# A change to a kernel

A Trainium2 kernel in raw Bass. Each change is traced through the code before it is run; then its result is given, and at the end why.

## The inputs

From the reference program:

~~~python
kernel_name = 'mk_xattn_ffn_d1_seqx_r2_e8bc42'
~~~

The reference program's inputs, by name, type and shape:

~~~text
x: float32 [4, 1024, 512]
ctx_1024: float32 [4, 1024, 512]
mask_BxS2_bf1: bool [4, 1024]
L0_ffn_wqkv: float32 [2, 512, 1536]
L0_ffn_q_scale: float32 [2, 64]
L0_ffn_k_scale: float32 [2, 64]
L0_ffn_wo: float32 [2, 512, 512]
L0_ffn_ln_g: float32 [2, 512]
L0_ffn_ln_b: float32 [2, 512]
L0_ffn_w1: float32 [2, 512, 2730]
L0_ffn_b1: float32 [2, 2730]
L0_ffn_w2: float32 [2, 1365, 512]
L0_ffn_b2: float32 [2, 512]
~~~

## The kernel

This version passes the check below. Parts that the changes do not touch are left out, as marked.

~~~python
import itertools
import numpy as np
import concourse.bass as bass
from concourse import mybir
from concourse.alu_op_type import AluOpType as ALU
F32 = mybir.dt.float32
F32R = mybir.dt.float32r
U8 = mybir.dt.uint8
ACT = mybir.ActivationFunctionType
AX = mybir.AxisListType.X
P = 128
BATCH, SEQ, DIM = 4, 1024, 512
TPB = SEQ // P
TILES = BATCH * TPB
HALF = DIM // 2
KC = DIM // P
# ... lines 17 to 22 left out
SHORT = HID - FULL * P
SPARE = P - SHORT
# ... lines 25 to 35 left out
SUM_AHEAD = 4
# ... lines 37 to 58 left out
    def wait_ge(self, sem, value):
        if value > self.passed.get(id(sem), 0):
            self.passed[id(sem)] = value
            self.engine.wait_ge(sem, value)
class Plan:
    def __init__(self, nc, start):
        self.nc, self.at = nc, start
    def tensor(self, name, shape, dtype=F32):
        size = int(np.prod(shape[1:])) * (1 if dtype == U8 else 4)
        t = self.nc.alloc_sbuf_tensor_at(name, shape, dtype, offset=self.at)
        self.at += (size + 31) // 32 * 32
        return t
    def ring(self, name, n, shape, dtype=F32, tail=""):
        return [self.tensor(f"{name}{i}{tail}", shape, dtype) for i in range(n)]
    def pair(self, name, shape):
        at = self.at
        t = self.tensor(name, shape, F32R)
        raw = self.nc.alloc_sbuf_tensor_at(name + "_raw", shape, F32, offset=at)
        return t, raw
class Mem:
    pass
def rows(t):
    return t // TPB, (t % TPB) * P
def window(t):
    k = t % TPB
    lo, hi = max(k - 1, 0), min(k + 1, TPB - 1)
    return lo, hi, (hi - lo + 1) * P, (lo - (k - 1)) * P
def reach(t):
    k = t % TPB
    w = min(k, 2) + 1
    return k, w, w * P, (k - w + 1) * P
def lap(n, ring, by=16):
    return by * (n // ring + 1)
PAIRS = HEADS // 2
LATE_PAIRS = (1, 2, 3)
PARTS = (2, 0, 1)
PROJECTED = ((0, 12, 20), (20, 30, 36))
def sums_at(s):
# ... lines 97 to 102 stand in the diff
def split_pieces(j):
    return (10, 11) if j == FULL else (j,)
def build(nc, x, ctx, mask, wqkv, q_scale, k_scale, wo, ln_g, ln_b, w1, b1, w2, b2, consts, out):
    S = Sems(nc)
    fixed = Plan(nc, FREE_BASE)
    ident = fixed.tensor("ident", [P, P])
    half_power = fixed.tensor("half_power", [P, 16])
    stats = fixed.tensor("stats", [P, 2, 32])
    small = fixed.tensor("small", [P, 4, 32])
    norm = fixed.tensor("norm", [P, 2, 32])
    phase_base = fixed.at
    bank_pair = nc.alloc_psum_tensor("bank_pair", [P, 2, 512], F32)[:, :, :]
    quad = nc.alloc_psum_tensor("quad", [P, 4, 512], F32)[:, :, :]
    banks = [nc.alloc_psum_tensor(f"bank{i}", [P, 512], F32)[:, :] for i in (0, 5)]
    banks = [banks[0], quad[:, 1, :], quad[:, 2, :], quad[:, 3, :], quad[:, 0, :], banks[1]]
    early_dram = [nc.dram_tensor(f"early{l}", [GROUP * P, DIM], F32).ap() for l in range(DEPTH)]
    x1_dram = nc.dram_tensor("x1_dram", [BATCH, SEQ, DIM], F32).ap()
    stream = [nc.dram_tensor(f"stream{i}", [BATCH, SEQ + 1, DIM], F32).ap() for i in range(2 * DEPTH)]
    plan = Plan(nc, phase_base)
    wqkv_h, wqkv_raw = plan.pair("wqkv_h", [P, KC, QKV])
    wqkv_l = plan.tensor("wqkv_l", [P, KC, QKV], F32R)
    at_wo = plan.at
    wo_h, wo_raw = plan.pair("wo_h", [P, KC, DIM])
    wo_l = plan.tensor("wo_l", [P, KC, DIM], F32R)
    at_late = plan.at
    at_early = at_late + LATE_BYTES
    at_ffn = at_early - FFN_EARLIER
    at_gain = at_ffn - 2 * DIM * 4
    at_out = at_early + EARLY_BYTES
    at_top = at_out + OUT_BYTES
    def attend_weight(part):
        if part == "wo":
            return wo_h[:, :, :], wo_l[:, :, :], wo_raw[:, :, :]
        cols = slice(part * DIM, (part + 1) * DIM)
        return wqkv_h[:, :, cols], wqkv_l[:, :, cols], wqkv_raw[:, :, cols]
    B = Mem()
    plan = Plan(nc, at_late)
    B.ctx_h = plan.tensor("ctx_h", [P, TPB, DIM], F32R)
    B.ctx_l = plan.tensor("ctx_l", [P, TPB, DIM], F32R)
    B.keyT_h = plan.tensor("keyT_h", [P, KC, SEQ], F32R)
    B.keyT_l = plan.tensor("keyT_l", [P, KC, SEQ], F32R)
    B.x_in = plan.ring("x_in", 7, [P, DIM])
    B.total = plan.ring("ctx_total", 1, [P, 2, DIM], F32R)
    B.ones = plan.tensor("ones", [P, P])
    B.one_row = plan.tensor("one_row", [1, P], F32R)
    B.soft = plan.tensor("soft", [P, 8, 8])
    assert plan.at <= at_early
    plan = Plan(nc, at_early)
    B.ctx_in = plan.ring("ctx_in", 3, [P, DIM])
    B.sum_in = plan.ring("sum_in", 2, [P, DIM])
    B.xn = plan.ring("xn", 2, [P, DIM])
    B.queryT = plan.ring("queryT", 2, [P, 2, DIM], F32R)
    assert plan.at >= at_early + ATTEND_FIRST_BYTES
    B.ctx_sum = plan.tensor("ctx_sum", [P, DIM])
    B.outside = plan.tensor("outside", [P, WIN])
    B.key_mask = plan.tensor("key_mask", [1, SEQ], U8)
    B.total += plan.ring("ctx_total_odd", 1, [P, 2, DIM], F32R)
    B.key_put = plan.tensor("key_put", [1, SEQ], F32R)
    B.masked_diag = plan.tensor("masked_diag", [P, P])
    B.even = plan.ring("even", 2, [P, P], F32R)
    B.score = plan.tensor("score", [P, WIN])
    B.prob = plan.ring("prob", 2, [P, WIN])
    B.probT = plan.ring("probT", 2, [P, 2, WIN], F32R)
    B.x1_out = plan.ring("x1_out", 2, [P, DIM])
    B.s_out = plan.ring("s_out", 2, [P, DIM])
    B.moments = plan.tensor("moments", [P, 8, 16])
# ... lines 169 to 264 left out
    def up_bank(m):
        return bank_pair[:, m, :] if m < 2 else banks[2 + (m + 1) % 3]
    def early_bank(t):
        return bank_pair[:, t % 2, :]
# ... lines 269 to 280 left out
    y_banks = [banks[0], bank_pair[:, 0, :], bank_pair[:, 1, :], banks[1]]
# ... lines 282 to 284 left out
    chunks = lambda s: s.rearrange("p (c n) -> p c n", c=KC)
    lower, upper = slice(0, HD), slice(HD, P)
    half_of = (lower, upper)
    def sync_program(e):
        w = Waits(e)
        def load(to, source, sem):
            e.dma_start(to, source).then_inc(sem, 16)
        def load_attend_weights(l):
            if l:
                w.wait_ge(S("down"), GROUP * ((l * GROUPS - 1) * HC + 3))
            wq = wqkv[l].rearrange("(c p) n -> p c n", p=P)
            for order, part in enumerate(PARTS):
                cols = slice(part * DIM, (part + 1) * DIM)
                load(wqkv_raw[:, :, cols], wq[:, :, cols], S("wqkv_in", order))
        def load_out_weights(l):
            if l:
                w.wait_ge(S("down"), GROUP * GROUPS * HC * l)
                w.wait_ge(S("u"), GROUPS * HC * l)
            load(wo_raw[:, :, :], wo[l].rearrange("(c p) n -> p c n", p=P), S("wqkv_in", 3))
        def wait_stored(l, feed, t):
            for i in (t, t - 1) if t else (t,):
                n = l * TILES + i
                if feed == "ffn":
                    w.wait_ge(S("a_store", n % 2), lap(n, 2))
                elif l:
                    w.wait_ge(S("f_store", (n - TILES) % GROUP), lap(n - TILES, GROUP))
                else:
                    w.wait_ge(S("s_store", i % 2), lap(i, 2))
        def load_shifted(to, src, t, sem):
            b, r = rows(t)
            load(to[:, 0:HALF], stream[src][b, 1 + r:1 + r + P, 0:HALF], sem)
            load(to[:, HALF:], stream[src][b, r:r + P, HALF:], sem)
        def band_load(t):
            b, r = rows(t)
            w.wait_ge(S("x1"), t - 6)
            load(B.x_in[t % 7][:, :], x[b, r:r + P, :], S("x_in", t % 7))
            w.wait_ge(S("ctx_turned"), t - 2)
            w.wait_ge(S("ctx_low"), t - 2)
# ... lines 323 to 329 stand in the diff
            load(ident[:, :], consts["ident"], S("ident_in"))
            load(B.outside[:, :], consts["outside"], S("outside_in"))
            for s in range(TILES + 7):
                if s + 1 < TILES:
                    band_load(s + 1)
                if s < TILES and s % TPB == 0:
                    w.wait_ge(S("key_put"), s // TPB)
                    load(B.key_mask[:, :], mask[s // TPB].unsqueeze(0), S("mask_in"))
                for t in sums_at(s + 1):
                    band_load_for_sum(t)
                if s == WEIGHTS_AT - 1:
                    for d in stream:
                        load(d[:, 0, :], consts["zeros"], S("zero_rows"))
# ... lines 343 to 349 stand in the diff
                t = s - 5
                if 0 <= t < TILES:
                    b, r = rows(t)
                    w.wait_ge(S("x1"), t + 1)
                    load(x1_dram[b, r:r + P, :], B.x1_out[t % 2][:, :], S("x1_store", t % 2))
                if s == WEIGHTS_AT:
                    load_attend_weights(0)
                    load_out_weights(0)
                t = s - 6
                if 0 <= t < TILES:
                    b, r = rows(t)
                    w.wait_ge(S("s_normed"), t + 1)
                    load(stream[0][b, 1 + r:1 + r + P, :], B.s_out[t % 2][:, :], S("s_store", t % 2))
        def attend_load(l, t):
            n = l * TILES + t
            w.wait_ge(S("h_turned"), n - 1)
            wait_stored(l, "attend", t)
            load_shifted(attends[l].h_in[n % 2], 2 * l, t, S("s_in", n % 2))
        def start_attend(l):
            A = attends[l]
            if l:
                w.wait_ge(S("down"), GROUP * ((l * GROUPS - 1) * HC + 5))
# ... lines 372 to 378 stand in the diff
            load(A.rope_cos[:, :, :], consts["rope_cos"], S("rope_in"))
            load(A.rope_sin[:, :, :], consts["rope_sin"], S("rope_in"))
            load(A.scales[:, 0:HD], q_scale[l].partition_broadcast(P), S("rope_in"))
            load(A.scales[:, HD:], k_scale[l].partition_broadcast(P), S("rope_in"))
            attend_load(l, 1)
        def attend(l):
            A, base = attends[l], l * TILES
            def load_residual(t):
                n, (b, r) = base + t, rows(t)
                w.wait_ge(S("a_out"), n - 1)
                load(A.res_in[n % 2][:, :], stream[2 * l][b, 1 + r:1 + r + P, :], S("s_res", n % 2))
            def store(t):
                n, (b, r) = base + t, rows(t)
                w.wait_ge(S("a_out"), n + 1)
                load(stream[2 * l + 1][b, 1 + r:1 + r + P, :], A.s_out[n % 2][:, :], S("a_store", n % 2))
            if l:
                w.wait_ge(S("down"), GROUP * GROUPS * HC * l)
                w.wait_ge(S("f_out"), base)
                for i in range(GROUP):
                    w.wait_ge(S("f_store", i), lap(base - GROUP + i, GROUP))
            else:
                w.wait_ge(S("mix"), TILES)
                w.wait_ge(S("x1"), TILES)
            load(A.far[:, :], consts["far"], S("far_in"))
            w.wait_ge(S("ln_normed"), base)
            load(ffns[l].gain[:, :], ln_g[l].partition_broadcast(P), S("gain_in"))
            load(ffns[l].shift[:, :], ln_b[l].partition_broadcast(P), S("gain_in"))
            for s in range(TILES + 3):
                t, tail = s - 2, s - 3
                if 0 <= t < TILES:
                    load_residual(t)
                if s + 2 < TILES and (l == 0 or s):
                    attend_load(l, s + 2)
                i = early_tile(s)
                if i is not None:
                    w.wait_ge(S("norm_sum"), base + s)
                    wait_stored(l, "ffn", i)
                    load_shifted(A.square[:, 0, :], 2 * l + 1, i, S("early_in"))
                    w.wait_ge(S("ln_normed"), base + i + 1)
                    load(early_dram[l][i * P:(i + 1) * P, :], A.square[:, 1, :], S("early_store"))
                for p in range(PAIRS):
# ... lines 420 to 426 left out
                    if (s, p) == (TILES - 6, 0):
                        if l:
                            w.wait_ge(S("down"), GROUP * GROUPS * HC * l)
                        else:
                            w.wait_ge(S("s_normed"), TILES)
                            for k in (0, 1):
                                w.wait_ge(S("x1_store", k), lap(TILES - 2 + k, 2))
                                w.wait_ge(S("s_store", k), lap(TILES - 2 + k, 2))
# ... lines 435 to 465 left out
        def ffn(l):
# ... lines 467 to 472 left out
            def load_residual(t):
                n, (b, r) = base + t, rows(t)
                if n >= GROUP:
                    w.wait_ge(S("f_store", n % GROUP), lap(n - GROUP, GROUP))
# ... lines 477 to 489 left out
            for k in (0, 1):
                w.wait_ge(S("a_store", k), lap(base + TILES - 2 + k, 2))
# ... lines 492 to 534 left out
        for i in range(GROUP):
            w.wait_ge(S("f_store", i), lap(DEPTH * TILES - GROUP + i, GROUP))
    def tensor_program(e):
        w = Waits(e)
        def transposes(bank, source, n, done):
            for i in range(n):
                ins = e.transpose(bank[:, i * P:(i + 1) * P], source[:, i * P:(i + 1) * P], ident[:, :])
            ins.then_inc(done, 1)
        def products(bank, lhs, rhs, first, last):
            e.matmul(bank, lhs[0], rhs[0], start=first, stop=False)
# ... lines 545 to 548 left out
        def band_mix(t):
            lo, hi, n, _ = window(t)
            bank = (banks[5], bank_pair[:, 1, :])[t % 2]
            w.wait_ge(S("probT_low"), t + 1)
            w.wait_ge(S("ctx_low"), t - t % TPB + hi + 1)
            w.wait_ge(S("x1"), t - 1)
            for i in range(n // P):
                products(bank, [B.probT[t % 2][:, h, i * P:(i + 1) * P] for h in (0, 1)],
                         (B.ctx_h[:, lo + i, :], B.ctx_l[:, lo + i, :]), i == 0, False)
            w.wait_ge(S("even"), t + 1)
            w.wait_ge(S("total_low"), t // TPB + 1)
            total = B.total[t // TPB % 2]
            e.matmul(bank, B.even[t % 2][:, :], total[:, 0, :], start=False, stop=False)
            e.matmul(bank, B.even[t % 2][:, :], total[:, 1, :], start=False, stop=True).then_inc(S("mix"), 1)
        def band_turn_probabilities(t):
            w.wait_ge(S("prob"), t + 1)
            w.wait_ge(S("probT_low"), t)
            transposes(banks[4], B.prob[t % 2], window(t)[2] // P, S("probT_turned"))
        def band_turn_query(t):
            w.wait_ge(S("xn_normed"), t + 1)
            w.wait_ge(S("queryT_low"), t)
            transposes(banks[1], B.xn[t % 2], KC, S("x_turned"))
        def band_turn_ctx(t):
            w.wait_ge(S("ctx_in", t % 3), lap(t, 3))
            w.wait_ge(S("keyT_low"), t)
            transposes(banks[0], B.ctx_in[t % 3], KC, S("ctx_turned"))
        def band_scores(t):
            lo, hi, n, _ = window(t)
            bank, keys = banks[2 + t % 2], slice(lo * P, (hi + 1) * P)
            w.wait_ge(S("queryT_low"), t + 1)
            w.wait_ge(S("keyT_low"), t - t % TPB + hi + 1)
            w.wait_ge(S("score_max"), t - 1)
            w.wait_ge(S("ones"), 2)
            w.wait_ge(S("key_put"), t // TPB + 1)
            e.matmul(bank[:, 0:n], B.one_row[:, :], B.key_put[:, keys], start=True, stop=False)
            for c in range(KC):
                ins = products(bank[:, 0:n], [B.queryT[t % 2][:, i, c * P:(c + 1) * P] for i in (0, 1)],
                               (B.keyT_h[:, c, keys], B.keyT_l[:, c, keys]), False, c == KC - 1)
            ins.then_inc(S("scores"), 1)
        def band_total(t):
# ... lines 589 to 597 stand in the diff
            if l:
                w.wait_ge(S("fhT_low"), n)
            else:
                w.wait_ge(S("queryT_low"), TILES)
            transposes(rows_bank(l, 0), attends[l].h_in[n % 2], KC, S("h_turned"))
        def project(l, t, first, last):
            A, base = attends[l], l * TILES
            n = base + t
            for at in range(first, last):
                part, (c, i) = PARTS[at // 12], divmod(at % 12, 3)
                bank = banks[0] if part == 2 else bank_pair[:, part, :]
                if (c, i) == (0, 0):
                    w.wait_ge(S("hT_low"), n + 1)
                    w.wait_ge(S("attend_weight_high"), KC * (4 * l + at // 12 + 1))
                    if part == 2:
                        w.wait_ge(S("v_rows"), n)
                        w.wait_ge(S("a_out"), base + max(0, t - 3))
                        if t == 0:
                            w.wait_ge(S("f_out") if l else S("keyT_low"), base - 3 if l else TILES)
                    else:
                        w.wait_ge(S("with_sin"), 2 * n - 1 + part)
                        if t == 0:
                            w.wait_ge(S("f_out") if l else S("x1") if part else S("total_low"),
                                      base - 2 + part if l else TILES if part else BATCH)
                cols = slice(part * DIM, (part + 1) * DIM)
                ins = e.matmul(bank, A.hT[n % 2][:, i % 2, c * P:(c + 1) * P], (wqkv_l if i == 2 else wqkv_h)[:, c, cols],
                               start=(c, i) == (0, 0), stop=(c, i) == (KC - 1, 2))
                if (c, i) == (KC - 1, 2) and part:
                    ins.then_inc(S("v_projected") if part == 2 else S("qk_projected"), 1)
        def band():
            w.wait_ge(S("ident_in"), 16)
            for s in range(TILES + 7):
                if 0 <= s - 5 < TILES:
                    band_mix(s - 5)
                if 0 <= s - 4 < TILES:
                    band_turn_probabilities(s - 4)
                if 0 <= s - 2 < TILES:
# ... lines 635 to 643 stand in the diff
                if s == TILES + 3:
                    project(0, 0, 0, 12)
        def attend(l):
            A, base = attends[l], l * TILES
            def turn_h(t):
                n = base + t
                w.wait_ge(S("s_in", n % 2), lap(n, 2, 32))
                w.wait_ge(S("hT_low"), n)
                if t == 2 and l:
                    w.wait_ge(S("f_out"), base)
                if t >= 3:
                    w.wait_ge(S("lmax"), 8 * (n - 3) + 4)
                if t >= 4:
                    wait_copied(n - 4, 1, 1)
                transposes(rows_bank(l, t), A.h_in[n % 2], KC, S("h_turned"))
            def turn_q(t):
                n = base + t
                w.wait_ge(S("qk_scaled"), 2 * n + 1)
                w.wait_ge(S("hT_low"), base + min(t + 3, TILES))
                if t >= 1:
                    wait_copied(n - 1, 0, 1)
                transposes(banks[1], A.turned_qk[:, 0, :], KC, S("q_turned"))
            def turn_k(t):
                n = base + t
                w.wait_ge(S("qk_scaled"), 2 * n + 2)
                w.wait_ge(S("kT_low"), n)
                if t >= 1:
                    wait_copied(n - 1, 0, 1)
                else:
                    w.wait_ge(S("u") if l else S("probT_low"), GROUPS * HC * l if l else TILES)
                transposes(banks[4], A.turned_qk[:, 1, :], KC, S("k_turned"))
            def scores(t, d):
                n = base + t
                U = 2 * n + d
                _, _, cols, first = reach(t)
                keys = slice(first, first + cols)
                w.wait_ge(S("qT_low"), n + 1)
                w.wait_ge(S("kT_low"), n + 1)
# ... lines 682 to 684 left out
                for p in (2 * d, 2 * d + 1):
# ... lines 686 to 690 left out
                    for q_part, k_part in ((0, 0), (1, 0), (0, 1)):
                        for i, half in enumerate(half_of):
                            ins = e.matmul(quad[:, pair_banks(p) + i, 0:cols], A.qT[n % 2][half, q_part, p * P:(p + 1) * P],
                                           A.kT[half, k_part, p, keys], start=q_part + k_part == 0, stop=k_part == 1)
                            if k_part:
                                ins.then_inc(S("lscores"), 1)
            def wait_scaled(n, p, i):
                if p not in LATE_PAIRS:
                    w.wait_ge(S("pscaled"), PAIRS * n + p + 1)
                elif i:
# ... lines 701 to 703 left out
            def turn_probabilities(t, d):
# ... lines 705 to 708 left out
                for p in duo(d):
                    for i in (0, 1):
                        wait_scaled(n, p, i)
                        for j in range(tiles):
                            ins = e.transpose(quad[:, pair_banks(p) + i, j * P:(j + 1) * P],
                                              A.prob[p][:, i, j * P:(j + 1) * P], ident[:, :])
                    ins.then_inc(S("lprobT_turned"), 1)
            def mix(t, d):
# ... lines 717 to 722 left out
                for turned, p in enumerate(duo(d)):
                    wait_copied(n, d, turned + 1)
                    for j in range(tiles):
                        for i, half in enumerate(half_of):
                            h = 2 * p + i
                            ins = e.matmul(banks[5][half, p * P:(p + 1) * P],
                                           A.v_rows[:, k - tiles + 1 + j, h * HD:(h + 1) * HD],
                                           A.probT[p % 2][:, i, j * P:(j + 1) * P], start=j == 0, stop=j == tiles - 1)
                    ins.then_inc(S("lmix"), 1)
            def project_out(t, half):
# ... lines 733 to 738 left out
                for c in (2 * half, 2 * half + 1):
                    ins = products(banks[0], [A.oT[:, i, c * P:(c + 1) * P] for i in (0, 1)],
                                   (wo_h[:, c, :], wo_l[:, c, :]), c == 0, c == KC - 1)
                if half:
                    ins.then_inc(S("wo_done"), 1)
# ... lines 744 to 807 left out
        def up(l, g, j, order, first=0, last=KC):
# ... lines 809 to 816 left out
            elif m > 4:
                w.wait_ge(S("u") if (m - 3) % 2 else S("gate"), step + (m - 3) // 2 + 1)
            for c in range(first, last):
# ... lines 820 to 822 left out
                ins = e.matmul(bank[0:n, :], low, hT[:, 0, c, :], start=False, stop=c == KC - 1)
            if last == KC:
                ins.then_inc(S("up_gate") if half else S("up"), 1)
        def ffn(l):
            Fm, base, step = ffns[l], l * TILES, l * GROUPS * HC
            def down(g, j):
# ... lines 829 to 832 left out
                for i in range(GROUP):
# ... lines 834 to 840 left out
                    if stacked(g, j):
# ... lines 842 to 845 left out
                        ins = e.matmul(y_banks[i], uT[0:2 * SHORT - SPARE, 1, rows_of],
                                       Fm.block_l[j][0:2 * SHORT - SPARE, at:at + DIM], start=False, stop=True)
                    else:
                        ins = products(y_banks[i], [uT[0:n, h, rows_of] for h in (0, 1)],
                                       (w2_part(Fm.block_h[j], j), w2_part(Fm.block_l[j], j)), j == 0, j == FULL)
                    ins.then_inc(S("down"), 1)
# ... lines 852 to 873 left out
    def scalar_program(e):
# ... lines 875 to 905 left out
        def band_total(t):
            if t % TPB < TPB - 1:
                return
            b = t // TPB
            w.wait_ge(S("total"), b + 1)
            w.wait_ge(S("mix"), TPB * (b - 1))
            copy(B.total[b % 2][:, 0, :], bank_pair[:, 0, :]).then_inc(S("total_high"), 1)
# ... lines 913 to 921 left out
        def band_turn_ctx(t):
# ... lines 923 to 926 left out
            w.wait_ge(S("ctx_in", t % 3), lap(t, 3))
# ... lines 928 to 930 left out
        def band_put_stream(t):
            w.wait_ge(S("x1_offset"), t + 1)
            if t >= 2:
                w.wait_ge(S("s_store", t % 2), lap(t - 2, 2))
            normalise(B.s_out[t % 2][:, :], B.x1_out[t % 2][:, :], B.moments[:, 4 + t % 4, :]).then_inc(S("s_normed"), 1)
# ... lines 936 to 955 left out
        def band():
# ... lines 957 to 959 left out
            for s in range(TILES + 7):
# ... lines 961 to 975 left out
                if 0 <= s + SUM_AHEAD - 1 < TILES:
                    band_total(s + SUM_AHEAD - 1)
# ... lines 978 to 981 left out
        def attend(l):
# ... lines 983 to 990 left out
            def square(t):
# ... lines 992 to 999 left out
                e.activation(flat(A.square[:, :, :]), flat(bank_pair), ACT.Square).then_inc(S("squared"), 1)
# ... lines 1001 to 1135 left out
    def vector_program(e):
        w = Waits(e)
        settled = itertools.count(1)
        def settle(ins):
            ins.then_inc(S("vector_settled"), 1)
# ... lines 1141 to 1148 left out
                e.tensor_tensor(lo, raw, lo.bitcast(F32), ALU.subtract).then_inc(S("attend_weight_low"), KC)
            else:
                w.wait_ge(S("attend_weight_round"), done + (KC if l else quarter + 1))
                low(lo[:, quarter, :], raw[:, quarter, :], lo[:, quarter, :], S("attend_weight_low"))
        def ffn_split(l, j, third=None):
            for piece in split_pieces(j):
                _, lo, raw = block_piece(l, piece)
                w.wait_ge(S("ffn_weight_round"), (HC + 1) * l + piece + 1)
                if third is None:
                    low(lo, raw, lo, S("ffn_weight_low"))
                else:
                    cols = slice(third * DIM, (third + 1) * DIM)
                    ins = e.tensor_tensor(lo[:, cols], raw[:, cols], lo[:, cols].bitcast(F32), ALU.subtract)
                    if third == 2:
                        ins.then_inc(S("ffn_weight_low"), 1)
        def band_moments(source, st, name, t):
            settle(e.bn_stats(st[:, 0:6], source))
            e.bn_aggr(st[:, 12:14], st[:, 0:6]).then_inc(S(name + "_moments"), 1)
        def band_query_statistics(t):
            w.wait_ge(S("x_in", t % 7), lap(t, 7))
            band_moments(B.x_in[t % 7][:, :], B.moments[:, t % 4, :], "x", t)
        def band_denominators(t):
            sm = B.soft[:, t % 8, :]
            w.wait_ge(S("prob"), t + 1)
            w.wait_ge(S("even"), t + 1)
            settle(e.scalar_tensor_tensor(out=sm[:, 4:5], in0=sm[:, 2:3], scalar=float(SEQ), in1=sm[:, 3:4],
                                          op0=ALU.mult, op1=ALU.add))
            e.reciprocal(sm[:, 5:6], sm[:, 4:5]).then_inc(S("band_rden"), 1)
        def band_total(t):
            if t % TPB < TPB - 1:
                return
            total = B.total[t // TPB % 2]
            w.wait_ge(S("total_high"), t // TPB + 1)
            low(total[:, 1, :], bank_pair[:, 0, :], total[:, 0, :], S("total_low"))
        def band_add_x(t):
            sm, x1 = B.soft[:, t % 8, :], B.x1_out[t % 2]
            w.wait_ge(S("mix"), t + 1)
            w.wait_ge(S("band_rden"), t + 1)
# ... lines 1187 to 1192 stand in the diff
            band_moments(x1[:, :], B.moments[:, 4 + t % 4, :], "x1", t)
        def band_split_probabilities(t):
            n, pt = window(t)[2], B.probT[t % 2]
            w.wait_ge(S("probT_high"), t + 1)
            low(pt[:, 1, 0:n], banks[4][:, 0:n], pt[:, 0, 0:n], S("probT_low"))
        def band_turn_query(t):
            q = B.queryT[t % 2]
            w.wait_ge(S("queryT_high"), t + 1)
            low(q[:, 1, :], banks[1], q[:, 0, :], S("queryT_low"))
        def band_turn_ctx(t):
            cols = slice(t % TPB * P, (t % TPB + 1) * P)
            w.wait_ge(S("keyT_high"), t + 1)
            low(B.keyT_l[:, :, cols], banks[0].rearrange("p (c n) -> p c n", c=KC), B.keyT_h[:, :, cols], S("keyT_low"))
        def band_exponents(t):
            _, _, n, off = window(t)
            w.wait_ge(S("scores"), t + 1)
            w.wait_ge(S("outside_in"), 16)
            w.wait_ge(S("prob"), t)
            e.tensor_tensor_reduce(B.score[:, 0:n], banks[2 + t % 2][:, 0:n], B.outside[:, off:off + n], -BAND_SCALE, -MASKED,
                                   ALU.add, ALU.min, B.soft[:, t % 8, 0:1]).then_inc(S("score_max"), 1)
        def split_first_rows(l):
            n = l * TILES
# ... lines 1215 to 1220 stand in the diff
                    band_query_statistics(s - 1)
                if 0 <= s - 4 < TILES:
                    band_denominators(s - 4)
                if 0 <= s - 5 < TILES:
                    band_add_x(s - 5)
                if s == TILES + 3:
                    split_first_rows(0)
                if 0 <= s - 4 < TILES:
                    band_split_probabilities(s - 4)
                if 0 <= s - 2 < TILES:
                    band_turn_query(s - 2)
                if 0 <= s - 1 < TILES:
                    band_turn_ctx(s - 1)
                if 0 <= s + SUM_AHEAD - 1 < TILES:
                    band_total(s + SUM_AHEAD - 1)
                if 0 <= s - 3 < TILES:
# ... lines 1237 to 1242 stand in the diff
                n = base + t
                h = A.hT[n % 2]
                w.wait_ge(S("hT_high"), n + 1)
                low(h[:, 1, :], rows_bank(l, t), h[:, 0, :], S("hT_low"))
            def divide(t, p):
                n, sm, cols = base + t, small[:, (base + t) % 2, :], reach(t)[2]
                prob = A.prob[p]
                inverse = sm[:, 16 + 2 * p:18 + 2 * p]
                w.wait_ge(S("lprob"), 8 * n + 2 * p + 2)
                e.reciprocal(inverse, sm[:, 8 + 2 * p:10 + 2 * p]).then_inc(S("rden"), 1)
                w.wait_ge(S("rden"), PAIRS * n + p + 1)
                if p in LATE_PAIRS:
                    ins = e.tensor_scalar(prob[:, 1, 0:cols], prob[:, 1, 0:cols], inverse[:, 1:2], None, ALU.mult)
                else:
                    ins = e.tensor_tensor(prob[:, :, 0:cols], prob[:, :, 0:cols],
                                          inverse.unsqueeze(2).to_broadcast([P, 2, cols]), ALU.mult)
                ins.then_inc(S("pscaled"), 1)
            def maximum(t, h):
                n, cols, sm = base + t, reach(t)[2], small[:, (base + t) % 2, :]
                u = 8 * n + h
                w.wait_ge(S("lscores"), u + 1)
                w.wait_ge(S("lprobT_turned"), 2 * (2 * n + h // 4 - 1))
                w.wait_ge(S("far_in"), 16 * (l + 1))
                e.tensor_tensor_reduce(A.prob[h // 2][:, h % 2, 0:cols], quad[:, pair_banks(h // 2) + h % 2, 0:cols],
                                       A.far[:, WIN - cols:], 1.0, BIG, ALU.add, ALU.min, sm[:, h:h + 1]).then_inc(S("lmax"), 1)
            def split_q(t):
                n = base + t
                q = A.qT[n % 2]
                w.wait_ge(S("qT_high"), n + 1)
                low(q[:, 1, :], banks[1], q[:, 0, :], S("qT_low"))
            def split_k(t):
                n, cols = base + t, slice(t % TPB * P, (t % TPB + 1) * P)
                w.wait_ge(S("kT_high"), n + 1)
                low(A.kT[:, 1, :, cols], chunks(banks[4]), A.kT[:, 0, :, cols], S("kT_low"))
            def norm_sum(t):
                n = base + t
                w.wait_ge(S("squared"), n + 1)
                e.tensor_reduce(norm[:, n % 2, 0:16], heads16(A.square[:, :, :]), AX, ALU.add).then_inc(S("norm_sum"), 1)
            def rope(t, part, to, table, name):
# ... lines 1282 to 1286 left out
                e.tensor_tensor(by_head(to[:, part, :]), by_head(bank_pair[:, part, :]),
                                cols.unsqueeze(1).to_broadcast([P, HEADS, HD]), ALU.mult).then_inc(S(name), 1)
# ... lines 1289 to 1292 left out
            def add_residual(t):
                n = base + t
                w.wait_ge(S("wo_done"), n + 1)
                w.wait_ge(S("s_res", n % 2), lap(n, 2))
                if n >= 2:
                    w.wait_ge(S("a_store", n % 2), lap(n - 2, 2))
                e.tensor_tensor(A.s_out[n % 2][:, :], banks[0], A.res_in[n % 2][:, :], ALU.add).then_inc(S("a_out"), 1)
# ... lines 1300 to 1349 left out
        def early_centre(l, t):
# ... lines 1351 to 1357 left out
            settle(e.scalar_tensor_tensor(out=square[:, 1, :], in0=square[:, 0, :], scalar=st[:, 12:13], in1=ffns[l].gain[:, :],
                                          op0=ALU.subtract, op1=ALU.mult))
        def early_scale(l, t):
            h = attends[l].square[:, 1, :]
            w.wait_ge(S("ln_rstd"), l * TILES + t + 1)
            e.scalar_tensor_tensor(out=h, in0=h, scalar=stats[:, t % 2, 15:16], in1=ffns[l].shift[:, :], op0=ALU.mult,
                                   op1=ALU.add).then_inc(S("ln_normed"), 1)
# ... lines 1365 to 1370 left out
        def normalise(l, t):
# ... lines 1372 to 1376 left out
            settle(e.scalar_tensor_tensor(out=h, in0=Fm.h_in[n % 2][:, :], scalar=st[:, 12:13], in1=Fm.gain[:, :],
                                          op0=ALU.subtract, op1=ALU.mult))
            w.wait_ge(S("ln_rstd"), n + 1)
            e.scalar_tensor_tensor(out=h, in0=h, scalar=st[:, 15:16], in1=Fm.shift[:, :], op0=ALU.mult,
                                   op1=ALU.add).then_inc(S("ln_normed"), 1)
# ... lines 1382 to 1386 left out
        def make_u(l, g, j):
# ... lines 1388 to 1391 left out
            e.scalar_tensor_tensor(out=Fm.u[q % 2][0:n, :], in0=up_bank(2 * (g * HC + j) + 1)[0:n, :],
                                   scalar=Fm.bias1[0:n, 0, j:j + 1], in1=Fm.gate[q % 2][0:n, :], op0=ALU.add,
                                   op1=ALU.mult).then_inc(S("u"), 1)
# ... lines 1395 to 1399 left out
        def ffn(l):
            Fm, base, step = ffns[l], l * TILES, l * GROUPS * HC
            def finish_group(g):
                for i in range(GROUP):
                    n = base + g * GROUP + i
                    res = (Fm.res_last if is_last(l, g * GROUP + i) else Fm.res[n % GROUP])[:, :]
                    w.wait_ge(S("res_x1") if l == DEPTH - 1 else S("res_bias"), g * GROUP + i + 1 if l == DEPTH - 1 else n + 1)
                    w.wait_ge(S("down"), GROUP * (step + g * HC + FULL) + i + 1)
                    e.tensor_tensor(res, y_banks[i], res, ALU.add).then_inc(S("f_out"), 1)
            for g in range(GROUPS):
                for j in range(HC):
                    if (g, j) > (0, 0):
                        make_u(l, g, j)
                    split_u(l, g, j)
                    if (g, j) == (0, 0):
                        ffn_split(l, 3)
                    if g == 0 and 4 <= j + 2 < HC:
                        ffn_split(l, j + 2)
                    if g and j == 1:
                        finish_group(g - 1)
                    if g + 1 < GROUPS and j in (1, 3, 5, 7):
                        moments(l, (g + 1) * GROUP + j // 2)
                        normalise(l, (g + 1) * GROUP + j // 2)
                    if g + 1 < GROUPS and j in (3, 5, 7, 9):
                        split_normalised(l, (g + 1) * GROUP + (j - 3) // 2, banks[5])
                    if l + 1 < DEPTH and g == GROUPS - 1 and j in (5, 7, 9):
                        attend_split(l + 1, (j - 5) // 2)
            if l + 1 < DEPTH:
                split_first_rows(l + 1)
            finish_group(GROUPS - 1)
        band()
        for l in range(DEPTH):
            attend(l)
            ffn(l)
    def pool_program(e):
        w = Waits(e)
        settled = itertools.count(1)
        def settle(ins):
            ins.then_inc(S("pool_settled"), 1)
            w.wait_ge(S("pool_settled"), next(settled))
        def band_add_to_sum(t):
            w.wait_ge(S("sum_in", t % 2), lap(t, 2))
            if t % TPB == 0:
# ... lines 1443 to 1449 stand in the diff
            w.wait_ge(S(name + "_moments"), n + 1)
            settle(e.tensor_scalar(st[:, 14:15], st[:, 13:14], 1.0, EPS, ALU.mult, ALU.add))
            return e.tensor_tensor(st[:, 15:16], st[:, 14:15], half_power[:, 0:1], ALU.pow)
        def band_offset(t, at, name):
            st = B.moments[:, at + t % 4, :]
            settle(reciprocal_deviation(st, name, t))
            e.tensor_scalar(st[:, 14:15], st[:, 12:13], st[:, 15:16], -1.0, ALU.mult,
                            ALU.mult).then_inc(S(name + "_offset"), 1)
        def band_ctx_low(t):
            k = t % TPB
            w.wait_ge(S("ctx_high"), t + 1)
            e.tensor_tensor(B.ctx_l[:, k, :], B.ctx_in[t % 3][:, :], B.ctx_h[:, k, :].bitcast(F32),
                            ALU.subtract).then_inc(S("ctx_low"), 1)
        def band_masks(t):
            if t % TPB == 0:
                b = t // TPB
                w.wait_ge(S("mask_in"), 16 * (b + 1))
                w.wait_ge(S("scores"), t)
                e.tensor_scalar(B.key_put[:, :], B.key_mask[:, :], HIDDEN, -HIDDEN, ALU.mult, ALU.add).then_inc(S("key_put"), 1)
        def band():
            e.memset(half_power[:, :], -0.5).then_inc(S("half_power"), 1)
            w.wait_ge(S("half_power"), 1)
            e.memset(B.ones[:, :], 1.0).then_inc(S("ones"), 1)
            w.wait_ge(S("ident_in"), 16)
            e.tensor_scalar(B.masked_diag[:, :], ident[:, :], -MASKED, 2 * MASKED, ALU.mult, ALU.add).then_inc(S("masked_diag"), 1)
            w.wait_ge(S("ones"), 1)
            e.tensor_scalar(B.one_row[:, :], B.ones[0:1, :], 1.0, 0.0, ALU.mult, ALU.add).then_inc(S("ones"), 1)
            for s in range(TILES + 7):
                if s > 4:
                    for t in sums_at(s):
                        band_add_to_sum(t)
                if 0 <= s - 1 < TILES:
                    band_offset(s - 1, 0, "x")
                if 0 <= s - 5 < TILES:
                    band_offset(s - 5, 4, "x1")
                if 0 <= s - 1 < TILES:
# ... lines 1486 to 1494 stand in the diff
                w.wait_ge(S("rope_in"), 64 * (l + 1))
                spread = A.scales[:, :].unsqueeze(1).to_broadcast([P, TPB, 2 * HD])
                for table in (A.rope_cos, A.rope_sin):
                    e.tensor_tensor(table[:, :, :], table[:, :, :], spread, ALU.mult).then_inc(S("rope_scaled"), 1)
            def wait_phase():
                if l:
                    w.wait_ge(S("down"), GROUP * GROUPS * HC * l)
                    w.wait_ge(S("f_out"), base)
                    w.wait_ge(S("f_store", 0), lap(base - GROUP, GROUP))
                else:
                    w.wait_ge(S("mix"), TILES)
                    w.wait_ge(S("x1"), TILES)
            def divide(t, p):
                n, cols, sm = base + t, reach(t)[2], small[:, (base + t) % 2, :]
                prob = A.prob[p][:, 0, 0:cols]
                w.wait_ge(S("rden"), PAIRS * n + p + 1)
                e.tensor_scalar(prob, prob, sm[:, 16 + 2 * p:17 + 2 * p], None, ALU.mult).then_inc(S("pscaled_pool"), 1)
            def inverse_norm(t):
                n = base + t
                nm = norm[:, n % 2, :]
                w.wait_ge(S("norm_sum"), n + 1)
                settle(e.tensor_scalar(nm[:, 0:16], nm[:, 0:16], NORM_FLOOR ** 2, 0.0, ALU.max, ALU.add))
                e.tensor_tensor(nm[:, 16:32], nm[:, 0:16], half_power[:, :], ALU.pow).then_inc(S("norm_inverse"), 1)
            def rotate(t, part):
                n, h2 = base + t, HD // 2
                turned, cos, sin = (by_head(x[:, part, :]) for x in (A.turned_qk, A.with_cos, A.with_sin))
                w.wait_ge(S("with_cos"), 2 * n + part + 1)
                w.wait_ge(S("with_sin"), 2 * n + part + 1)
                w.wait_ge(S("k_turned") if part else S("q_turned"), n)
                for a, b in ((0, h2), (h2, 0)):
                    e.tensor_tensor(turned[:, :, a:a + h2], cos[:, :, a:a + h2], sin[:, :, b:b + h2],
                                    ALU.add).then_inc(S("rotated"), 1)
            def scale_rotated(t, part):
                n = base + t
                turned = by_head(A.turned_qk[:, part, :])
                inverse = norm[:, n % 2, 16 + part * HEADS:16 + (part + 1) * HEADS]
                w.wait_ge(S("rotated"), 4 * n + 2 * (part + 1))
                w.wait_ge(S("norm_inverse"), n + 1)
                e.tensor_tensor(turned, turned, inverse.unsqueeze(2).to_broadcast([P, HEADS, HD]),
                                ALU.mult).then_inc(S("qk_scaled"), 1)
# ... lines 1535 to 1555 left out
        def ffn(l):
            Fm, base = ffns[l], l * TILES
            def residual(t):
# ... lines 1559 to 1562 left out
                else:
                    w.wait_ge(S("res_in", n % GROUP), lap(n, GROUP))
                w.wait_ge(S("bias2_in"), 16 * (l + 1))
                e.tensor_tensor(res, res, Fm.bias2[:, :], ALU.add).then_inc(S("res_bias"), 1)
                if l == DEPTH - 1:
# ... lines 1568 to 1570 left out
                    e.tensor_tensor(res, res, (Fm.x1_last if is_last(l, t) else Fm.x1_in)[:, :], ALU.add).then_inc(S("res_x1"), 1)
# ... lines 1572 to 1628 left out
~~~

## The check

Each version is built for the chip and then run in the instruction-level simulator with its race detector on. The run must end, and the outputs must be finite and agree with the reference within bounds. A version can fail by a data race, a semaphore race, a deadlock, NaN or inf, wrong values, a read of memory that it has not written, or a refusal by the build. The simulator fills memory that was never written with NaN and refuses most reads of bytes that still belong to an earlier tile.

## Change 1, to the kernel above

~~~diff
--- before.py
+++ after.py
@@ -97,6 +97,8 @@
     if s > 4:
         return (s + SUM_AHEAD - 1,) if s + SUM_AHEAD - 1 < TILES else ()
     return (2 * s - 2, 2 * s - 1) if s > 0 else ()
+def summed(t):
+    return t // 2 + 1 if t < TPB else t + 1 - TPB // 2
 def early_tile(s):
     i, odd = divmod(s - NORMALISE_AT, 2)
     return i if 0 <= i < GROUP and not odd else None
@@ -323,7 +325,10 @@
             load(B.ctx_in[t % 3][:, :], ctx[b, r:r + P, :], S("ctx_in", t % 3))
         def band_load_for_sum(t):
             b, r = rows(t)
-            w.wait_ge(S("ctx_sum"), t - 1)
+            if t % 2 and t <= TPB + 1:
+                w.wait_ge(S("odd_sum"), t // 2)
+            elif t >= 2:
+                w.wait_ge(S("ctx_sum"), summed(t - 2))
             load(B.sum_in[t % 2][:, :], ctx[b, r:r + P, :], S("sum_in", t % 2))
         def band():
             band_load(0)
@@ -343,7 +348,7 @@
                 if s == TILES + 1:
                     w.wait_ge(S("zero_rows"), 16 * len(stream))
                     w.wait_ge(S("x_turned"), TILES - 1)
-                    w.wait_ge(S("ctx_sum"), TILES)
+                    w.wait_ge(S("ctx_sum"), summed(TILES - 1))
                     attend_load(0, 0)
                 if s == TILES + 3:
                     start_attend(0)
@@ -372,7 +377,7 @@
             else:
                 w.wait_ge(S("ctx_turned"), TILES)
                 w.wait_ge(S("ctx_low"), TILES)
-                w.wait_ge(S("ctx_sum"), TILES)
+                w.wait_ge(S("ctx_sum"), summed(TILES - 1))
                 w.wait_ge(S("scores"), TILES)
             if l:
                 attend_load(l, 0)
@@ -589,9 +594,14 @@
             if t % TPB < TPB - 1:
                 return
             w.wait_ge(S("ones"), 1)
-            w.wait_ge(S("ctx_sum"), t + 1)
+            w.wait_ge(S("ctx_sum"), summed(t))
             w.wait_ge(S("total_low"), t // TPB)
-            e.matmul(bank_pair[:, 0, :], B.ones[:, :], B.ctx_sum[:, :], start=True, stop=True).then_inc(S("total"), 1)
+            first = t < TPB
+            ins = e.matmul(bank_pair[:, 0, :], B.ones[:, :], B.ctx_sum[:, :], start=True, stop=not first)
+            if first:
+                w.wait_ge(S("odd_sum"), TPB // 2)
+                ins = e.matmul(bank_pair[:, 0, :], B.ones[:, :], B.x1_out[1][:, :], start=False, stop=True)
+            ins.then_inc(S("total"), 1)
         def turn_first_rows(l):
             n = l * TILES
             w.wait_ge(S("s_in", n % 2), lap(n, 2, 32))
@@ -635,9 +645,11 @@
                     band_turn_query(s - 2)
                 if 0 <= s - 1 < TILES:
                     band_turn_ctx(s - 1)
+                if TPB <= s + SUM_AHEAD - 1 < TILES:
+                    band_total(s + SUM_AHEAD - 1)
                 if 0 <= s - 3 < TILES:
                     band_scores(s - 3)
-                if 0 <= s + SUM_AHEAD - 1 < TILES:
+                if 0 <= s + SUM_AHEAD - 1 < TPB:
                     band_total(s + SUM_AHEAD - 1)
                 if s == TILES + 2:
                     turn_first_rows(0)
@@ -1187,6 +1199,8 @@
             if t >= 2:
                 w.wait_ge(S("x1_store", t % 2), lap(t - 2, 2))
                 w.wait_ge(S("s_normed"), t - 1)
+            elif t:
+                w.wait_ge(S("total"), 1)
             e.scalar_tensor_tensor(out=x1[:, :], in0=(banks[5], bank_pair[:, 1, :])[t % 2], scalar=sm[:, 5:6],
                                    in1=B.x_in[t % 7][:, :], op0=ALU.mult, op1=ALU.add).then_inc(S("x1"), 1)
             w.wait_ge(S("x1"), t + 1)
@@ -1215,6 +1229,14 @@
             h = attends[l].hT[n % 2]
             w.wait_ge(S("hT_high"), n + 1)
             low(h[:, 1, :], rows_bank(l, 0), h[:, 0, :], S("hT_low"))
+        def band_add_odd(t):
+            w.wait_ge(S("sum_in", 1), lap(t, 2))
+            if t == 1:
+                ins = e.tensor_scalar(B.x1_out[1][:, :], B.sum_in[1][:, :], 1.0, 0.0, ALU.mult, ALU.add)
+            else:
+                w.wait_ge(S("odd_sum"), t // 2)
+                ins = e.tensor_tensor(B.x1_out[1][:, :], B.x1_out[1][:, :], B.sum_in[1][:, :], ALU.add)
+            ins.then_inc(S("odd_sum"), 1)
         def band():
             for s in range(TILES + 7):
                 if 0 <= s - 1 < TILES:
@@ -1237,6 +1259,8 @@
                     band_exponents(s - 3)
                 if 0 <= s - WEIGHTS_AT - 3 < 4 * KC:
                     attend_split(0, *divmod(s - WEIGHTS_AT - 3, KC))
+                if 1 <= s <= TPB // 2:
+                    band_add_odd(2 * s - 1)
         def attend(l):
             A, base = attends[l], l * TILES
             def split_h(t):
@@ -1443,7 +1467,7 @@
                 w.wait_ge(S("total"), t // TPB)
                 ins = e.tensor_scalar(B.ctx_sum[:, :], B.sum_in[t % 2][:, :], 1.0, 0.0, ALU.mult, ALU.add)
             else:
-                w.wait_ge(S("ctx_sum"), t)
+                w.wait_ge(S("ctx_sum"), summed(t) - 1)
                 ins = e.tensor_tensor(B.ctx_sum[:, :], B.ctx_sum[:, :], B.sum_in[t % 2][:, :], ALU.add)
             ins.then_inc(S("ctx_sum"), 1)
         def reciprocal_deviation(st, name, n):
@@ -1486,9 +1510,8 @@
                     band_ctx_low(s - 1)
                 if 0 <= s - 2 < TILES:
                     band_masks(s - 2)
-                if s <= 4:
-                    for t in sums_at(s):
-                        band_add_to_sum(t)
+                if 1 <= s <= 4:
+                    band_add_to_sum(2 * s - 2)
         def attend(l):
             A, base = attends[l], l * TILES
             def scale_tables():
~~~

### Trace

**Step 1. The hunks, in order.**
- New helper `summed(t)`: the `ctx_sum` count after tile t.
- `band_load_for_sum`: the slot-reuse wait on `sum_in[t % 2]` moves to `odd_sum` for odd t <= 9, else to `ctx_sum` at `summed(t - 2)`.
- Two sync waits on `ctx_sum` (s == TILES + 1 and `start_attend`): from TILES to `summed(TILES - 1)`.
- Tensor `band_total`: for t < 8 a second matmul adds `B.ones` times `B.x1_out[1]` into `bank_pair[:, 0, :]`, after a wait on `odd_sum`.
- Tensor loop: batches 1 to 3 call `band_total` before `band_scores`; batch 0 still calls it after.
- Vector `band_add_x`: t = 1 waits for `total` >= 1.
- Vector: new `band_add_odd`, writing `x1_out[1]` from `sum_in[1]` and incrementing `odd_sum`.
- Vector loop: `band_add_odd(2 * s - 1)` at the end of trips s = 1 to 4.
- Pool `band_add_to_sum`: its self-wait becomes `summed(t) - 1`.
- Pool loop: trips 1 to 4 add only tile 2s - 2.

**Step 2. Does `summed` match the increments of `ctx_sum`?** With TPB = 8, pool adds tiles 0, 2, 4, 6 (counts 1, 2, 3, 4), then tiles 8 to 31 (counts 5 to 28). `summed` gives 1, 2, 3, 4 for t = 0, 2, 4, 6, then `summed(7)` = 4, `summed(8)` = 5, `summed(15)` = 12 and `summed(31)` = 28. The self-wait for t = 2 is 1, for t = 9 it is 5, and for t = 31 it is 27. The counts agree everywhere, so the three changed end waits can be met.

**Step 3. Can a load overwrite a `sum_in` slot still being read?** Slot 1: t = 3 waits `odd_sum` >= 1, t = 5 waits 2, t = 7 waits 3 and t = 9 waits 4, each meaning the previous odd tile has been consumed. t = 11 waits `summed(9)` = 6, which is pool's add of tile 9. Slot 0: t = 2 waits 1, t = 8 waits `summed(6)` = 4, t = 10 waits 5. Each load follows the reader of the previous one, and only one load per slot semaphore is in flight. The vector waits `lap(1, 2)` = 16, then 32, 48, 64; pool's first wait on slot 1 is 80 for tile 9. Slot reuse is ordered.

**Step 4. Are the bytes of `x1_out[1]` safe as a borrowed accumulator?** The first trip, t = 1, writes the whole [128, 512] tile with `tensor_scalar`, so nothing unwritten is read. t = 3, 5, 7 wait for the vector's own `odd_sum` at 1, 2, 3. The Trainium skill says that the DRAIN between VectorE instructions does not make a read-after-write safe; these waits are what order it. The later overwrite by `band_add_x(1)` waits for `total` >= 1, which is attached to the second matmul, the one that reads `x1_out[1]`. `band_add_x(0)` writes slot 0 only. The operands are F32 in SBUF, as `ctx_sum` is, so the new matmul has the same operand form.

**Step 5. Does the two-matmul group accumulate properly?** The first matmul has `start=True, stop=False`, the second `start=False, stop=True`, both over the full 512 columns of `bank_pair[:, 0, :]`. No other matmul stands between them on the tensor queue, and `band_mix` uses `banks[5]` and `bank_pair[:, 1, :]`. The sum of even and odd parts is the batch total. Nothing wrong here arithmetically.

**Step 6. Can the first three trips advance?** Sync at s = 0 loads sum tiles 0 and 1 with no wait. Vector trip 1 ends with `band_add_odd(1)`, giving `odd_sum` 1. Sync at s = 1 then loads 2 and 3; vector trip 2 adds tile 3, count 2. Sync at s = 2 loads 4 and 5; vector trip 3 adds tile 5, count 3. Sync at s = 3 can load tiles 6 and 7. In these trips the vector's `band_total` gets t = 4, 5, 6 and returns at `if t % TPB < TPB - 1`. These trips show no cycle in the printed lines.

**Step 7. What happens in vector trip s = 4?** `SUM_AHEAD = 4`, so the loop line `band_total(s + SUM_AHEAD - 1)` calls `band_total(7)`. 7 % 8 = 7 does not return, so it issues `w.wait_ge(S("total_high"), t // TPB + 1)`, a wait for 1 that nothing has passed before. In the printed order this call precedes `band_exponents(1)`, the `attend_split` test and the new `if 1 <= s <= TPB // 2: band_add_odd(2 * s - 1)`. Therefore `band_add_odd(7)` stands behind the wait on the same queue, and `odd_sum` is 3 when the vector stops.

**Step 8. Who raises `total_high` to 1?** The scalar's `band_total(7)` does, by `copy(...).then_inc(S("total_high"), 1)`, after `w.wait_ge(S("total"), b + 1)` with b = 0. `total` is raised by the tensor's `ins.then_inc(S("total"), 1)`, where for t = 7 `ins` is the second matmul. Ahead of it stands `w.wait_ge(S("odd_sum"), TPB // 2)`, a wait for 4.

**Step 9. Could another increment open the loop?** `odd_sum` is a name new in this diff, and its only increment is in `band_add_odd`, called for t = 1, 3, 5, 7 at s = 1, 2, 3, 4. The fourth comes only after the vector's wait. The cycle is: vector (`total_high` >= 1) on scalar (`total` >= 1) on tensor (`odd_sum` >= 4) on vector's `band_add_odd(7)`. Before the change the tensor waited for pool's `ctx_sum` instead, which did not hang on the vector's `band_total`, so the same vector position was harmless.

**Step 10. The remaining moves.** Calling `band_total` before `band_scores` for batches 1 to 3 needs `ctx_sum` counts 12, 20, 28 and `total_low` 1, 2, 3; pool's additions there are of sums only and the count arithmetic fits. Pool's tile 8 waits `total` >= 1, which joins the stalled chain rather than breaking it.

**Step 11. Weighing.** The counts, slots and accumulation close. The cycle at vector trip 4 does not depend on any timing: each queue runs its waits in program order, and three waits lead back to an instruction behind the first. The forecast is a hang in the first batch, before any output is stored.

Verdict before the run: it deadlocks (chance of passing: 2 in 100).

### Result

The version deadlocked.

~~~text
DeadlockException: Deadlock detected!
simulate(): machine quiescent with 27 timeline(s) still parked — deadlock:
  core 0 I-1807: parked on SemWait { wait: SyncWait { sync_type: semaphore, id: 112, ant_name: Some("odd_sum"), wait_mode: sem_ge_imm, wait_value: Some(4), wait_reg: None }, receive_overhead_ns: 29 }
  core 0 I-19883: parked on SemWait { wait: SyncWait { sync_type: semaphore, id: 197, ant_name: Some("total"), wait_mode: sem_ge_imm, wait_value: Some(1), wait_reg: None }, receive_overhead_ns: 8 }
  core 0 I-24302: parked on SemWait { wait: SyncWait { sync_type: semaphore, id: 227, ant_name: Some("total_high"), wait_mode: sem_ge_imm, wait_value: Some(1), wait_reg: None }, receive_overhead_ns: 7 }
[cut]
~~~

## Trying a fix

Steps 7 to 9 found this fault. The printed lines, before the cut, show `odd_sum` awaited at 4 (tensor), `total` at 1 (scalar) and `total_high` at 1 (vector): that cycle. The repair must issue `band_add_odd(7)` before the vector's `band_total(7)`; moving the call keeps the split sum.

~~~diff
--- before.py
+++ after.py
@@ -1254,4 +1254,6 @@
                 if 0 <= s - 1 < TILES:
                     band_turn_ctx(s - 1)
+                if 1 <= s <= TPB // 2:
+                    band_add_odd(2 * s - 1)
                 if 0 <= s + SUM_AHEAD - 1 < TILES:
                     band_total(s + SUM_AHEAD - 1)
@@ -1260,6 +1262,4 @@
                 if 0 <= s - WEIGHTS_AT - 3 < 4 * KC:
                     attend_split(0, *divmod(s - WEIGHTS_AT - 3, KC))
-                if 1 <= s <= TPB // 2:
-                    band_add_odd(2 * s - 1)
         def attend(l):
             A, base = attends[l], l * TILES
~~~

The stalled run had the vector parked in `band_total(7)`, so everything ahead of the new position was reached. There `band_add_odd(7)` needs only `sum_in[1]` at 64 and `odd_sum` at 3, which tile 5 supplies. The fourth count frees tensor, scalar and vector in turn. No count or size changes. The remaining risk is a race or ordering fault in later batches that the deadlock hid; the slot and accumulator waits printed appear complete. Chance of passing: 88 in 100.

The patched version passed the check.

The pass confirms that moving the call cures the deadlock; it was run in the simulator, not on a chip. No hunk was tested alone. The move adds no wait, but `band_exponents` in trips 3 and 4 now queues behind the odd add. "`odd_sum` awaited at 4 (tensor)" is not established: the message names no engine, and sync's load of tile 9 waits for the same count. Likewise `total` at 1 "(scalar)": pool's tile 8 waits for it too.

## Why change 1 failed

The rule comes from the code: an engine's stream runs in program order, so an increment placed behind a wait cannot help to satisfy that wait.

Before the change, the count that the tensor's `band_total` waited for came from pool, whose add of tile 7 stood behind no wait for `total` or `total_high`.

A chip would hang too: the waits are the kernel's own, and the Trainium skill's page on debugging hangs lists an unsatisfiable set of semaphore waits as a cause.

The trace in hindsight. The forecast was right, and steps 7 to 9 decided it. A recount gives the same figures: `summed` ends at 28, batches 1 to 3 need 12, 20 and 28, tile 9 waits for `odd_sum` 4, and `lap(9, 2)` is 80. Step 2's "three changed end waits" is three only with the tensor's `summed(t)` counted in; the diff shows two waits that go from `TILES` to `summed(TILES - 1)`, as step 1 says. No second fault showed. The patched version keeps the borrowed `x1_out[1]`, the two-matmul group and the `summed` counts unchanged, so its pass fits the closings of steps 2 to 5 in the simulator.

To carry over. When an increment moves to another engine or to another place in a queue, list every wait that stands before it on the queue where it now is, and follow each back to see whether its producer needs that same increment.
